# A change to a kernel

A Trainium2 kernel in raw Bass. Each change is traced through the code before it is run; then its result is given, and at the end why.

## The kernel

This version passes the check below. Parts that the changes do not touch are left out, as marked.

~~~python
from contextlib import ExitStack
import numpy as np
import concourse.bass as bass
from concourse import mybir
P = 128
ALU = mybir.AluOpType
ACT = mybir.ActivationFunctionType
AX_X = mybir.AxisListType.X
F32 = mybir.dt.float32
F32R = mybir.dt.float32r
BF16 = mybir.dt.bfloat16
U32 = mybir.dt.uint32
# ... lines 13 to 31 left out
):
    B, CH, S, D = x.shape
    E, _, F = W1.shape
    DC, SC, FC = D // P, S // P, F // P
    T = B * S
# ... lines 37 to 48 left out
    with ExitStack() as ctx:
# ... lines 50 to 53 left out
        bank = [ctx.enter_context(nc.psum_tensor(f"bank{i}", [P, 512], F32)) for i in range(8)]
# ... lines 55 to 76 left out
        WCOLS = DC * F + FC * D
        PIECE = WCOLS // 4
        w_raw = sb("w_raw", [P, 2, WCOLS])
        w_hi = sb("w_hi", [P, 2, WCOLS], F32R)
        w_lo = sb("w_lo", [P, 2, WCOLS], F32R)
        VCOLS = D + 2
        attn_hi = w_hi[:, 1, :]
        attn_lo = w_lo[:, 1, :]
# ... lines 85 to 90 left out
        xT_hi, xT_lo = halves(0, 2, DC, S)
        yT_hi, yT_lo = halves(2 * DC * S, DC, S)
        wqk_hi, wqk_lo = halves(3 * DC * S, DC, D)
# ... lines 94 to 99 left out
        assert 2 * PIECE + BAND <= WCOLS
        band_hi, band_lo = [t[:, 0, 2 * PIECE:2 * PIECE + BAND].rearrange("p (t f n) -> p t f n", t=TAPS, f=2)
                            for t in (w_hi, w_lo)]
# ... lines 103 to 110 left out
        edges_abs = tokens_mem[:, 0:4 * D].rearrange("p (c f s) -> p c f s", c=DC, f=2)
        xT = sb("xT", [P, 2, DC, S])
# ... lines 113 to 143 left out
        onehots = sb("onehots", [P, B + 1, E], BF16)
# ... lines 145 to 156 left out
        def hidden_halves(n):
            if n >= FC * (E - 1) + 2:
                c = slice((n % FC) * CAP, (n % FC + 1) * CAP)
                return w_hi[:, E % 2, c], w_lo[:, E % 2, c]
# ... lines 161 to 204 left out
        edges_ready = sem("edges_ready")
        xT_ready = sem("xT_ready")
# ... lines 207 to 214 left out
        xT_hi_ready = sem("xT_hi_ready")
        xT_lo_ready = sem("xT_lo_ready")
# ... lines 217 to 220 left out
        scores_done = sem("scores_done")
# ... lines 222 to 242 left out
        w_hi_ready = sem("w_hi_ready")
        w_lo_ready = sem("w_lo_ready")
# ... lines 245 to 259 left out
        AHEAD_CONV, AHEAD_GRAY = 2, 3
        L = B - 1
        SPLIT_AT, SPLIT_EARLY = 4, 2
# ... lines 263 to 265 left out
        def _(sp):
# ... lines 267 to 271 left out
            def load_first(e):
                if e >= 2:
                    sp.wait_ge(w_lo_ready, 4 * (e - 1))
                sp.dma_start(w_raw[:, e % 2, 0:DC * F].rearrange("p (c f) -> p c f", c=DC),
                             W1[e].rearrange("(c p) f -> p c f", p=P)).then_inc(w_in[e % 2], 16)
            def load_second(e):
                sp.dma_start(w_raw[:, e % 2, DC * F:WCOLS].rearrange("p (c d) -> p c d", c=FC),
# ... lines 279 to 300 left out
            for i in range(B + 2):
# ... lines 302 to 308 left out
                if i + AHEAD_GRAY + 2 < B:
                    load_picture(i + AHEAD_GRAY + 2)
            for i in range(TR):
                sp.wait_ge(rows_out[i], 16 * SC * len(range(i, B, TR)))
# ... lines 313 to 322 left out
            for i in range(2):
                sp.wait_ge(lone_out[i], 16 * (B // 2))
                sp.wait_ge(z_out[i], 16 * NS * (E // 2))
        @block.gpsimd
        def _(pool):
            steps = [0]
            def step(ins):
                steps[0] += 1
                ins.then_inc(pool_step, 1)
            def settle():
                pool.wait_ge(pool_step, steps[0])
            def link(ins):
                step(ins)
                settle()
            link(pool.memset(tap_mask[:, :, :], 0.0))
            for dy in range(TAPS):
                pool.affine_select(out=tap_mask[:, dy], in_=tap_mask[:, dy],
                                   compare_op=ALU.not_equal, fill=1.0, base=TAPS - dy,
                                   pattern=[[-1, SPAN]], channel_multiplier=1).then_inc(mask_ready, 1)
            for half in (gray_hi, gray_lo):
                step(pool.memset(half[:, :, :, 0:1].bitcast(F32), 0.0))
                step(pool.memset(half[:, :, :, PAD_COLS - 1:PAD_COLS].bitcast(F32), 0.0))
            settle()
            link(pool.memset(ident[:, :], 0.0))
            pool.affine_select(out=ident[:, :], in_=ident[:, :], compare_op=ALU.not_equal, fill=1.0,
                               base=0, pattern=[[-1, P]], channel_multiplier=1).then_inc(pool_const, 1)
            link(pool.memset(blank[:, :], 0.0))
            pool.memset(blank[:, D + 1:D + 2].bitcast(U32), NOWHERE).then_inc(pool_const, 1)
            step(pool.memset(causal[:, :], 0.0))
            step(pool.memset(tri[:, :], 1.0))
            step(pool.memset(ones[:, :], 1.0))
            step(pool.memset(onehots[:, 0, :], 0.0))
            step(pool.memset(ymv[:, :, :], 1.0))
            settle()
            step(pool.affine_select(out=causal[:, S - P:S], in_=causal[:, S - P:S], compare_op=ALU.is_ge,
                                    fill=MASKED, base=0, pattern=[[-1, P]], channel_multiplier=1))
            step(pool.affine_select(out=tri[:, :], in_=tri[:, :], compare_op=ALU.is_ge, fill=0.0,
                                    base=0, pattern=[[1, P]], channel_multiplier=-1))
            step(pool.iota(rank[:, :, :], pattern=[[0, SC], [-1, E]], base=E, channel_multiplier=0,
                           allow_small_or_imprecise_dtypes=True))
# ... lines 363 to 378 stand in the diff
                    pool.wait_ge(t_ready, SC * (b - 1))
                link(pool.tensor_tensor(rstd[:, b % 2], ve[:, :], minus_half[:, 0:SC], ALU.pow))
                pool.tensor_tensor(nmr[:, b % 2], nmean[:, :], rstd[:, b % 2], ALU.mult).then_inc(rstd_ready, 1)
            def number_rows(b):
                if b >= TR:
                    pool.wait_ge(rows_out[b % TR], 16 * SC * (b // TR))
                step(pool.tensor_copy(trow[:, b % TR, :, D + 1:D + 2].bitcast(U32),
                                      token_id[:, SC * b:SC * b + SC].unsqueeze(2)))
            def scale_lone(b):
                link(pool.tensor_tensor(v2[:, :], rstd[:, b % 2], rstd[:, b % 2], ALU.mult))
                link(pool.tensor_tensor(v2n[:, :], v2[:, :], mv[:, :, 1], ALU.mult))
                link(pool.tensor_scalar(v2e[:, :], v2n[:, :], 1.0, EPS / 4, ALU.mult, ALU.add))
                if b >= 2:
                    pool.wait_ge(lone_ready, b - 1)
                pool.tensor_tensor(lone_scale[:, b % 2], v2e[:, :], minus_half[:, 0:SC], ALU.pow
                                   ).then_inc(lone_scale_ready, 1)
            def exp_bias(b):
                pool.wait_ge(nmax_ready, SC * (b + 1))
                pool.wait_ge(rowc_ready, b + 1)
                if b >= 1:
                    pool.wait_ge(probs_ready, b)
                link(pool.tensor_tensor(nfull[:, :], nmax[:, :], rowc[:, :], ALU.subtract))
                pool.tensor_tensor(nbias[:, :], nfull[:, :], rowc[:, :], ALU.add).then_inc(nbias_ready, 1)
            def scatter(b):
                pool.wait_ge(slot_ready, b + 1)
                pool.wait_ge(factor_ready, b + 1)
                settle()
                if b == 0:
                    pool.wait_ge(blanked, 16 * BLANKS)
                for s in range(SC):
                    pool.indirect_dma_start(
# ... lines 410 to 437 stand in the diff
            scale_lone(L - 1)
            number_rows(L)
            scale_rows(L)
            scale_lone(L)
            scatter(L - 2)
            scatter(L - 1)
            scatter(L)
            def scale_out(e):
                pool.wait_ge(yvar_ready, e + 1)
                if e >= 2:
                    pool.wait_ge(z_ready, e - 1)
                link(pool.tensor_tensor(yrstd[:, e % 2], yve[:, :], minus_half[:, 0:NS], ALU.pow))
                pool.tensor_tensor(ynmr[:, e % 2], ynmean[:, :], yrstd[:, e % 2], ALU.mult).then_inc(yrstd_ready, 1)
            def scatter_tile(e, j):
                n = SLOTS[j][1]
                pool.indirect_dma_start(
                    out_rows, bass.IndirectOffsetOnAxis(ap=ein[0:n, e, j, D + 1:D + 2].bitcast(U32), axis=0),
                    z[0:n, e % 2, j, :], None, bounds_check=T - 1, oob_is_err=False
                ).then_inc(z_out[e % 2], 16)
            def scatter_out(e):
                if e == 0:
                    for i in range(2):
                        pool.wait_ge(lone_out[i], 16 * (B // 2))
                pool.wait_ge(z_ready, e + 1)
                for j in range(NS):
                    scatter_tile(e, j)
            for e in range(E - 1):
                scale_out(e)
                if e < E - 2:
                    scatter_out(e)
            def scale_last(j):
                e, c = E - 1, slice(j, j + 1)
                pool.wait_ge(yvar_ready, E + j)
                link(pool.tensor_tensor(yrstd[:, e % 2, c], yve[:, c], minus_half[:, c], ALU.pow))
                pool.tensor_tensor(ynmr[:, e % 2, c], ynmean[:, c], yrstd[:, e % 2, c], ALU.mult
                                   ).then_inc(yrstd_ready, 1)
            scale_last(0)
            scatter_out(E - 2)
            for j in range(NS):
                if j + 1 < NS:
# ... lines 478 to 481 left out
        def _(act):
# ... lines 483 to 495 left out
            def edges(b):
                if b >= 1:
                    act.wait_ge(xT_ready, b)
                for c in range(DC):
                    act.wait_ge(conv_done, DC * b + c + 1)
                    act.activation(edges_abs[:, c].rearrange("p f s -> p (f s)"), bank[c][:, :], ACT.Abs
                                   ).then_inc(edges_ready, 1)
            def tokens_high(b):
                act.wait_ge(xT_ready, b + 1)
                if b >= 2:
                    act.wait_ge(scores_done, b - 1)
                act.activation(xT_hi[:, b % 2], xT[:, b % 2], ACT.Copy).then_inc(xT_hi_ready, 1)
            def project_keys(b):
                act.wait_ge(y_done, b + 1)
                if b >= 1:
                    act.wait_ge(scores_done, b)
# ... lines 512 to 557 left out
                                         scale=lone_scale[:, b % 2, s:s + 1])
                ins.then_inc(lone_ready, 1)
            def t_t(b):
                act.wait_ge(tT_done, b + 1)
                if b >= 1:
                    act.wait_ge(logits_done, b)
                act.activation(tT[:, :, :].rearrange("p c s -> p (c s)"), bank[2][:, :], ACT.Copy
                               ).then_inc(tT_ready, 1)
            def route_exp(b):
                act.wait_ge(lsub_ready, b + 1)
                act.activation(lexp[:, :, :], lsub[:, :, :], ACT.Exp).then_inc(lexp_ready, 1)
            def split_high(n):
                e, k = divmod(n, 4)
                c = slice(k * PIECE, (k + 1) * PIECE)
                act.wait_ge(w_in[e % 2], 32 * (e // 2 + 1))
                if e >= 2:
                    act.wait_ge(h_used, FC * (e - 1))
                act.activation(w_hi[:, e % 2, c], w_raw[:, e % 2, c], ACT.Copy).then_inc(w_hi_ready, 1)
            act.dma_start(taps[:, :], bass.AP(scharr.tensor, 0, [[0, 1], [1, TAP_COLS]])).then_inc(taps_in, 16)
            act.wait_ge(scaled_ready, 1)
            act.wait_ge(mask_ready, 1)
            for dx in range(TAPS):
                for f in range(2):
                    tap = f * TAPS * TAPS + dx
                    ins = act.activation(band[:, dx, f, :], tap_mask[:, 0], ACT.Copy, scale=half_taps[:, tap:tap + 1])
                ins.then_inc(part_ready, 1)
            act.wait_ge(first_pix, 16)
            act.activation(red[:, 0, 0], pix[:, 0, 0, 0], ACT.Copy, scale=GRAY[0]).then_inc(first_red, 1)
            act.wait_ge(pix_in[0], 16)
            act.activation(red[:, 0, 1], pix[:, 0, 0, 1], ACT.Copy, scale=GRAY[0]).then_inc(red_ready, 1)
            band_high()
            gray_high(0)
            scale_red(1)
            gray_high(1)
            edges(0)
            act.wait_ge(setup_mm, 1)
            for c in range(DC):
                ins = act.activation(wvT_hi[:, c, 0:D], bank[2][:, c * D:(c + 1) * D], ACT.Copy)
            ins.then_inc(wv_hi_ready, 1)
            tokens_high(0)
# ... lines 598 to 604 stand in the diff
                    t_t(i - 2)
# ... lines 606 to 613 stand in the diff
                if 0 <= i - SPLIT_AT < SPLIT_EARLY:
                    split_high(i - SPLIT_AT)
                if i == 0:
                    scale_red(AHEAD_GRAY)
                elif i + AHEAD_GRAY < B:
                    scale_red(i + AHEAD_GRAY)
                project_values(i)
                row_constant(i)
                if i >= 1:
                    norm_rows(i - 1)
                if i == L - 1:
                    project_keys(L)
                probs(i)
                if i + AHEAD_GRAY < B:
                    gray_high(i + AHEAD_GRAY)
                if i + AHEAD_CONV < B:
                    edges(i + AHEAD_CONV)
            t_t(L - 2)
            project_values(L)
            row_constant(L)
            prob_t(L - 1)
            probs(L)
            prob_t(L)
            norm_lone(L - 2)
            norm_rows(L - 1)
            t_t(L - 1)
            route_exp(L - 2)
            norm_rows(L)
            route_exp(L - 1)
            t_t(L)
            norm_lone(L - 1)
            route_exp(L)
            norm_lone(L)
            for n in range(SPLIT_EARLY, 4):
                split_high(n)
            def ein_t(e):
                if e >= 2:
                    act.wait_ge(h_done, FC * (e - 1))
                for c, b in enumerate((3, 7)):
                    act.wait_ge(einT_done, DC * e + c + 1)
                    act.activation(einT_hi[:, e % 2, c, :], bank[b][:, 0:CAP], ACT.Copy).then_inc(einT_hi_ready, 1)
# ... lines 655 to 669 left out
            def norm_out(e):
# ... lines 671 to 673 left out
                for j, (_, n) in enumerate(SLOTS):
# ... lines 675 to 696 left out
            for j, (_, n) in enumerate(SLOTS):
# ... lines 698 to 702 left out
        def _(dve):
# ... lines 704 to 712 left out
            def make_gray(b):
                dve.wait_ge(red_ready, b + 1)
                link(dve.scalar_tensor_tensor(red[:, b % 2], pix[:, b % 2, 1], GRAY[1], red[:, b % 2],
                                              ALU.mult, ALU.add))
                dve.scalar_tensor_tensor(red[:, b % 2], pix[:, b % 2, 2], GRAY[2], red[:, b % 2],
                                         ALU.mult, ALU.add).then_inc(gray_ready, 1)
            def gray_low(b):
                dve.wait_ge(gray_hi_ready, b + 1)
                dve.tensor_tensor(gray_lo[:, b % 2, :, 1:D + 1], red[:, b % 2],
                                  gray_hi[:, b % 2, :, 1:D + 1].bitcast(F32), ALU.subtract).then_inc(gray_lo_ready, 1)
            def make_band(dx):
                dve.wait_ge(part_ready, dx + 1)
                for dy in range(1, TAPS):
                    for f in range(2):
                        tap = (f * TAPS + dy) * TAPS + dx
                        ins = dve.scalar_tensor_tensor(band[:, dx, f, :], tap_mask[:, dy], half_taps[:, tap:tap + 1],
                                                       band[:, dx, f, :], ALU.mult, ALU.add)
                        if dx < TAPS - 1 or dy < TAPS - 1:
                            step(ins)
                        else:
                            ins.then_inc(band_ready, 1)
                    if dy < TAPS - 1:
                        settle()
            dve.memset(one_row[:, :], 1.0).then_inc(row_ready, 1)
            dve.wait_ge(taps_spread, 1)
            dve.tensor_scalar(half_taps[:, :], bank[4][:, 0:TAP_COLS], 0.5, None, ALU.mult).then_inc(scaled_ready, 1)
            dve.wait_ge(mask_ready, TAPS)
            dve.wait_ge(scaled_ready, 1)
            for dx in range(TAPS):
                make_band(dx)
            dve.wait_ge(pool_const, 1)
            dve.wait_ge(first_red, 1)
            link(dve.scalar_tensor_tensor(red[:, 0, 0], pix[:, 0, 1, 0], GRAY[1], red[:, 0, 0], ALU.mult, ALU.add))
            step(dve.scalar_tensor_tensor(red[:, 0, 0], pix[:, 0, 2, 0], GRAY[2], red[:, 0, 0], ALU.mult, ALU.add))
            dve.wait_ge(red_ready, 1)
            link(dve.scalar_tensor_tensor(red[:, 0, 1], pix[:, 0, 1, 1], GRAY[1], red[:, 0, 1], ALU.mult, ALU.add))
            dve.scalar_tensor_tensor(red[:, 0, 1], pix[:, 0, 2, 1], GRAY[2], red[:, 0, 1],
                                     ALU.mult, ALU.add).then_inc(gray_ready, 1)
            gray_low(0)
            dve.wait_ge(band_hi_ready, 1)
            dve.tensor_tensor(band_lo[:, :, :, :], band[:, :, :, :], band_hi[:, :, :, :].bitcast(F32), ALU.subtract
# ... lines 754 to 759 stand in the diff
                if b == 0 and s == 0:
                    dve.wait_ge(consts_in, 32)
                ins = dve.tensor_tensor(xb[:, b % 2, s, :], bank[2][:, s * D:(s + 1) * D], bvb[:, :], ALU.add)
                step(ins) if s < SC - 1 else ins.then_inc(xb_ready, 1)
            def keys_low(b):
                dve.wait_ge(yT_hi_ready, b + 1)
                for c in range(DC):
                    ins = dve.scalar_tensor_tensor(yT_lo[:, c, :], bank[3][:, c * S:(c + 1) * S],
                                                   key_bias[:, c:c + 1], yT_hi[:, c, :].bitcast(F32),
                                                   ALU.add, ALU.subtract)
                    if c < DC - 1:
                        step(ins)
                ins.then_inc(yT_ready, 1)
            def softmax_max(b):
                dve.wait_ge(scores_done, b + 1)
                if b >= 1:
                    dve.wait_ge(probs_ready, b)
                for s in range(SC):
                    n = (s + 1) * P
                    dve.tensor_tensor_reduce(score[:, s, 0:n], bank[6][:, s * S:s * S + n],
                                             causal[:, S - n:S], -SCALE, -MASKED, ALU.add, ALU.min,
                                             nmax[:, s:s + 1]).then_inc(nmax_ready, 1)
            def softmax_sum(b):
                dve.wait_ge(probs_ready, b + 1)
                step(dve.reciprocal(rinv[:, b % 2, :], psumr[:, b % 2, :]))
            def attend(b):
                dve.wait_ge(attn_done, b + 1)
                settle()
                dve.wait_ge(xb_ready, b + 1)
                if b >= 2:
                    dve.wait_ge(t_ready, SC * (b - 1))
                for s in range(SC):
                    dve.scalar_tensor_tensor(resid[:, b % 2, s, :], bank[5][:, s * D:(s + 1) * D],
                                             rinv[:, b % 2, s:s + 1], xb[:, b % 2, s, :], ALU.mult, ALU.add
                                             ).then_inc(resid_ready, 1)
                for s in range(SC):
                    dve.wait_ge(resid_ready, SC * b + s + 1)
                    step(dve.bn_stats(stats[:, s, :], resid[:, b % 2, s, :]))
                if b >= 1:
                    dve.wait_ge(lone_scale_ready, b)
# ... lines 800 to 804 left out
                dve.tensor_scalar(ve[:, :], mv[:, :, 1], EPS, None, ALU.add).then_inc(var_ready, 1)
            def route(b):
                dve.wait_ge(logits_done, b + 1)
                logits = route_bank(b)[:, LOGITS:LOGITS + SC * E].rearrange("p (s e) -> p s e", e=E)
                link(dve.tensor_reduce(lmax[:, :], logits, AX_X, ALU.max))
                peak = lmax[:, :].unsqueeze(2).broadcast_to([P, SC, E])
                step(dve.tensor_tensor(hit[:, :, :], logits, peak, ALU.is_equal))
                dve.tensor_tensor(lsub[:, :, :], logits, peak, ALU.subtract).then_inc(lsub_ready, 1)
                settle()
                link(dve.tensor_tensor(hrank[:, :, :], hit[:, :, :], rank[:, :, :], ALU.mult))
                link(dve.tensor_reduce(best[:, b % 2], hrank[:, :, :], AX_X, ALU.max))
                dve.tensor_tensor(onehot[:, b % 2], rank[:, :, :],
                                  best[:, b % 2].unsqueeze(2).broadcast_to([P, SC, E]), ALU.is_equal
                                  ).then_inc(onehot_ready, 1)
            def tally(b):
                dve.wait_ge(onehot_ready, b + 1)
                link(dve.tensor_tensor(onehots[:, b + 1, :], onehots[:, b, :], onehot[:, b % 2, 0, :], ALU.add))
                link(dve.tensor_tensor(onehots[:, b + 1, :], onehots[:, b + 1, :], onehot[:, b % 2, 1, :],
                                       ALU.add))
            def factor(b):
                dve.wait_ge(lexp_ready, b + 1)
                link(dve.tensor_reduce(lsum[:, :], lexp[:, :, :], AX_X, ALU.add))
                dve.reciprocal(trow[:, b % TR, :, D], lsum[:, :]).then_inc(factor_ready, 1)
            def assign(b):
                dve.wait_ge(count_done, b + 1)
                dve.wait_ge(onehot_ready, b + 1)
                count = route_bank(b)[:, COUNTS:COUNTS + SC * E].rearrange("p (s e) -> p s e", e=E)
                step(dve.tensor_tensor(mine[:, :, :], onehot[:, b % 2], count, ALU.mult))
                step(dve.tensor_scalar(base[:, :], best[:, b % 2], -float(CAP), float(E * CAP - 1),
                                       ALU.mult, ALU.add))
                settle()
                link(dve.tensor_reduce(place[:, :], mine[:, :, :], AX_X, ALU.add))
                step(dve.tensor_scalar(over[:, :], place[:, :], float(CAP), float(NOWHERE), ALU.is_gt, ALU.mult))
                step(dve.tensor_tensor(basep[:, :], base[:, :], place[:, :], ALU.add))
                settle()
                if b >= TR:
                    dve.wait_ge(rows_out[b % TR], 16 * SC * (b // TR))
                dve.tensor_tensor(slot[:, b % TR, :], basep[:, :], over[:, :], ALU.add).then_inc(slot_ready, 1)
            dve.wait_ge(setup_mm, 2)
            link(dve.tensor_copy(wqk_hi.rearrange("p a b -> p (a b)"), bank[3][:, :]))
            dve.tensor_tensor(wqk_lo.rearrange("p a b -> p (a b)"), bank[3][:, :],
                              wqk_hi.bitcast(F32).rearrange("p a b -> p (a b)"), ALU.subtract
                              ).then_inc(setup_ev, 1)
            dve.wait_ge(wv_hi_ready, 1)
# ... lines 849 to 860 stand in the diff
            step(dve.tensor_copy(key_bias[:, :], bank[4][:, 0:DC]))
            step(dve.tensor_scalar(bias_dot[:, :], bank[4][:, 2 * DC:2 * DC + 1], SCALE, None, ALU.mult))
            settle()
            dve.tensor_tensor(wvT_lo[:, :, D:VCOLS], biases, wvT_hi[:, :, D:VCOLS].bitcast(F32),
                              ALU.subtract).then_inc(setup_ev, 1)
# ... lines 866 to 873 stand in the diff
                    attend(i - 1)
                if i >= 2:
                    factor(i - 2)
                    tally(i - 2)
                residual_in(i, 0)
                residual_in(i, 1)
                softmax_max(i)
                if i == L - 1:
                    keys_low(L)
                if i >= 2:
                    assign(i - 2)
                if i + AHEAD_GRAY < B:
                    make_gray(i + AHEAD_GRAY)
# ... lines 887 to 892 stand in the diff
            attend(L - 1)
            softmax_sum(L)
            attend(L)
            route(L - 2)
            tally(L - 2)
            factor(L - 2)
            route(L - 1)
            tally(L - 1)
            assign(L - 2)
            factor(L - 1)
            assign(L - 1)
# ... lines 904 to 915 stand in the diff
                    ins = dve.tensor_tensor(einT_lo[:, e % 2, c, :], bank[b][:, 0:CAP],
                                            einT_hi[:, e % 2, c, :].bitcast(F32), ALU.subtract)
                    ins.then_inc(einT_ready, 1)
            def hidden(e, j):
                n = FC * e + j
                dve.wait_ge(h_hi_ready, n + 1)
                hi, lo = hidden_halves(n)
                dve.scalar_tensor_tensor(lo, bank[n % 2][:, 0:CAP], 0.0, hi.bitcast(F32), ALU.max, ALU.subtract
                                         ).then_inc(h_ready, 1)
            def expert_out(e):
                if e >= 2:
                    dve.wait_ge(z_ready, e - 1)
                dve.wait_ge(turned, e + 1)
                for j, (_, n) in enumerate(SLOTS):
                    at, o = TURNED[j]
                    dve.scalar_tensor_tensor(y[0:n, e % 2, j, :], bank[at][0:n, o:o + D],
                                             ein[0:n, e, j, D:D + 1], ein[0:n, e, j, 0:D],
                                             ALU.mult, ALU.add).then_inc(y_ready, 1)
            def expert_stats(e):
                for j, (_, n) in enumerate(SLOTS):
                    dve.wait_ge(y_ready, NS * e + j + 1)
                    step(dve.bn_stats(ystats[0:n, j, :], y[0:n, e % 2, j, :]))
            def expert_var(e):
                if e >= 1:
                    dve.wait_ge(yrstd_ready, e)
                settle()
                for j, (_, n) in enumerate(SLOTS):
                    step(dve.bn_aggr(ymv[0:n, j, :], ystats[0:n, j, :]))
                settle()
# ... lines 945 to 951 stand in the diff
            for e in range(E):
                for j in range(FC):
                    hidden(e, j)
                    if e >= 1:
                        if j in (0, 1):
                            split_low(4 * e + 2 + j)
                        if j == 3:
                            expert_out(e - 1)
                        if j == (7 if e < E - 1 else 4):
                            expert_stats(e - 1)
                        if j == (7 if e < E - 1 else 5):
                            expert_var(e - 1)
                    if e + 1 < E:
                        if j in (4, 6):
                            split_low(4 * (e + 1) + (j - 4) // 2)
                        if j == 5:
                            ein_t(e + 1)
            e = E - 1
            dve.wait_ge(yrstd_ready, e)
            for j, (_, n) in enumerate(SLOTS):
                dve.wait_ge(last_done, j + 1)
                dve.scalar_tensor_tensor(y[0:n, e % 2, j, :], bank[LAST_BANKS[j]][0:n, 0:D],
                                         ein[0:n, e, j, D:D + 1], ein[0:n, e, j, 0:D],
                                         ALU.mult, ALU.add).then_inc(y_ready, 1)
                dve.wait_ge(y_ready, NS * e + j + 1)
                link(dve.bn_stats(ystats[0:n, j, :], y[0:n, e % 2, j, :]))
                link(dve.bn_aggr(ymv[0:n, j, :], ystats[0:n, j, :]))
                step(dve.tensor_scalar(ynmean[:, j:j + 1], ymv[:, j, 0:1], -1.0, None, ALU.mult))
                dve.tensor_scalar(yve[:, j:j + 1], ymv[:, j, 1:2], EPS, None, ALU.add).then_inc(yvar_ready, 1)
                settle()
        @block.tensor
        def _(pe):
            def product(to, a, b, first, last):
                (ah, al), (bh, bl) = a, b
                pe.matmul(to, ah, bh, start=first, stop=False)
                pe.matmul(to, ah, bl, start=False, stop=False)
                return pe.matmul(to, al, bh, start=False, stop=last)
            def setup():
                pe.wait_ge(attn_w_in, 16 * 3)
                pe.wait_ge(pool_const, 1)
# ... lines 992 to 1016 left out
            def convolve(b):
                pe.wait_ge(gray_hi_ready, b + 1)
                for c in range(DC):
                    if b >= 1:
                        pe.wait_ge(edges_ready, DC * (b - 1) + c + 1)
# ... lines 1022 to 1034 left out
            def project_keys(b):
                pe.wait_ge(xT_lo_ready, b + 1)
                if b >= 1:
                    pe.wait_ge(rowc_ready, b)
                for c in range(DC):
                    for k in range(DC):
                        w = slice(c * P, (c + 1) * P)
                        ins = product(bank[3][:, c * S:(c + 1) * S], (wqk_hi[:, k, w], wqk_lo[:, k, w]),
                                      (xT_hi[:, b % 2, k, :], xT_lo[:, b % 2, k, :]), k == 0, k == DC - 1)
                ins.then_inc(y_done, 1)
            def tokens_as_rows(b):
                if b >= 2:
                    pe.wait_ge(tT_ready, b - 1)
                for s in range(SC):
                    for c in range(DC):
                        ins = pe.transpose(bank[2][:, s * D + c * P:s * D + (c + 1) * P],
                                           xT[:, b % 2, c, s * P:(s + 1) * P], ident[:, :])
                ins.then_inc(xnat_done, 1)
            def project_values(b):
                pe.wait_ge(yT_ready, b + 1)
                for s, (at, o) in enumerate(((3, 0), (4, VALUES))):
# ... lines 1056 to 1061 left out
                    t = slice(s * P, (s + 1) * P)
                    for k in range(DC):
                        ins = product(bank[at][:, o:o + VCOLS], (xT_hi[:, b % 2, k, t], xT_lo[:, b % 2, k, t]),
                                      (wvT_hi[:, k, :], wvT_lo[:, k, :]), k == 0, k == DC - 1)
                ins.then_inc(v_done, 1)
            def scores(b):
                if b >= 1:
                    pe.wait_ge(nmax_ready, SC * b)
                for s in range(SC):
                    n = (s + 1) * P
                    for k in range(DC):
                        q = slice(s * P, (s + 1) * P)
                        ins = product(bank[6][:, s * S:s * S + n], (yT_hi[:, k, q], yT_lo[:, k, q]),
                                      (xT_hi[:, b % 2, k, 0:n], xT_lo[:, b % 2, k, 0:n]), k == 0, k == DC - 1)
                ins.then_inc(scores_done, 1)
# ... lines 1077 to 1080 left out
                pe.transpose(bank[7][:, 2 * P:3 * P], prob[:, 1, P:2 * P], ident[:, :]).then_inc(pT_done, 1)
            def attend(b):
                pe.wait_ge(probT_ready, b + 1)
                if b >= 1:
                    pe.wait_ge(resid_ready, SC * b)
                pe.matmul(bank[5][:, 0:D], probT[:, 0:P], val[:, b % 2, 0, :], start=True, stop=True)
                pe.matmul(bank[5][:, D:2 * D], probT[:, P:2 * P], val[:, b % 2, 0, :], start=True, stop=False)
                pe.matmul(bank[5][:, D:2 * D], probT[:, 2 * P:3 * P], val[:, b % 2, 1, :], start=False, stop=True
                          ).then_inc(attn_done, 1)
            def turn(b):
                pe.wait_ge(t_ready, SC * (b + 1))
                pe.wait_ge(xb_ready, min(b + 2, B))
                for c in range(DC):
                    for s in range(SC):
                        ins = pe.transpose(bank[2][:, c * S + s * P:c * S + (s + 1) * P],
                                           trow[:, b % TR, s, c * P:(c + 1) * P], ident[:, :])
                ins.then_inc(tT_done, 1)
            def logits(b):
                if b == 0:
                    pe.wait_ge(consts_in, 32)
                pe.wait_ge(tT_ready, b + 1)
                if b >= L - 1:
                    pe.wait_ge(edges_ready, DC * B)
                else:
                    if b >= 1:
                        pe.wait_ge(slot_ready, b)
                    pe.wait_ge(rowc_ready, b + 2 if b < L - 2 else B)
                for s in range(SC):
                    for k in range(DC):
                        o = LOGITS + s * E
                        ins = pe.matmul(route_bank(b)[:, o:o + E], tT[:, k, s * P:(s + 1) * P], wr[:, k, :],
                                        start=(k == 0), stop=(k == DC - 1))
                ins.then_inc(logits_done, 1)
            def count(b):
                pe.wait_ge(onehot_ready, b + 1)
                if b < L - 1:
                    pe.wait_ge(rowc_ready, min(b + 3, B))
                o, acc = COUNTS, route_bank(b)
                pe.matmul(acc[:, o:o + E], ones[:, :], onehots[:, b, :], start=True, stop=False)
                pe.matmul(acc[:, o:o + E], tri[:, :], onehot[:, b % 2, 0, :], start=False, stop=True)
                pe.matmul(acc[:, o + E:o + 2 * E], ones[:, :], onehots[:, b, :], start=True, stop=False)
# ... lines 1122 to 1127 stand in the diff
            convolve(0)
            setup()
            setup_biases()
            convolve(1)
            pe.wait_ge(setup_ev, 1)
            project_keys(0)
            for i in range(L):
                if i >= 1:
                    prob_t(i - 1)
                if 1 <= i:
                    project_keys(i)
                tokens_as_rows(i)
                if i >= 2:
                    logits(i - 2)
                if i >= 1:
                    attend(i - 1)
                project_values(i)
                scores(i)
                if i >= 2:
                    count(i - 2)
                if i + AHEAD_CONV < B:
                    convolve(i + AHEAD_CONV)
                if i == L - 1:
                    project_keys(L)
                if i >= 1:
                    turn(i - 1)
            project_values(L)
            scores(L)
            prob_t(L - 1)
            tokens_as_rows(L)
            attend(L - 1)
# ... lines 1159 to 1164 stand in the diff
            turn(L)
# ... lines 1166 to 1171 stand in the diff
                    pe.wait_ge(einT_ready, DC * e)
                for c, b in enumerate((3, 7)):
                    for j, (o, n) in enumerate(SLOTS):
                        ins = pe.transpose(bank[b][:, o:o + n], ein[0:n, e, j, c * P:(c + 1) * P],
                                           ident[0:n, 0:n])
                    ins.then_inc(einT_done, 1)
            def hidden(e, j):
                n = FC * e + j
                if j == 0:
                    pe.wait_ge(w_lo_ready, 4 * e + 2)
                if n >= 2:
                    pe.wait_ge(h_ready, n - 1)
                for k in range(DC):
                    if j == 0:
                        pe.wait_ge(einT_ready, DC * e + k + 1)
                    w = slice(k * F + j * P, k * F + (j + 1) * P)
                    ins = product(bank[n % 2][:, 0:CAP], (w_hi[:, e % 2, w], w_lo[:, e % 2, w]),
                                  (einT_hi[:, e % 2, k, :], einT_lo[:, e % 2, k, :]), k == 0, k == DC - 1)
                ins.then_inc(h_done, 1)
            def wait_hidden(e, j):
                pe.wait_ge(h_ready, FC * e + j + 1)
                if j % 4 == 0:
                    pe.wait_ge(w_lo_ready, 4 * e + 3 + j // 4)
            def halves_of_hidden(n, cols):
                return [half[:, cols] for half in hidden_halves(n)]
            def halves_of_second(e, first, end):
                return w_hi[:, e % 2, first:end], w_lo[:, e % 2, first:end]
            def expert_out(e, j):
                n = FC * e + j
                wait_hidden(e, j)
                w = DC * F + j * D
                for c in range(DC):
                    if j == 0 and e >= 1:
                        pe.wait_ge(sum_ready, DC * (e - 1) + c + 1)
                    ins = product(bank[SUM_BANKS[c]][:, 0:CAP], halves_of_second(e, w + c * P, w + (c + 1) * P),
                                  halves_of_hidden(n, slice(0, CAP)), j == 0, j == FC - 1)
                    if j == FC - 1 and c < DC - 1:
                        ins.then_inc(chunk_done, 1)
                ins.then_inc(h_used, 1)
            def turn_out(e):
# ... lines 1212 to 1220 left out
            def last_tile(i, j):
                o, m = SLOTS[i]
                w = DC * F + j * D
                ins = product(bank[LAST_BANKS[i]][0:m, 0:D], halves_of_hidden(FC * (E - 1) + j, slice(o, o + m)),
# ... lines 1225 to 1269 left out
~~~

## The check

Each version is built for the chip and then run in the instruction-level simulator with its race detector on. The run must end, and the outputs must be finite and agree with the reference within bounds. A version can fail by a data race, a semaphore race, a deadlock, NaN or inf, wrong values, a read of memory that it has not written, or a refusal by the build. The simulator fills memory that was never written with NaN and refuses most reads of bytes that still belong to an earlier tile.

## Change 1, to the kernel above

~~~diff
--- before.py
+++ after.py
@@ -363,16 +363,6 @@
             step(pool.iota(token_id[:, :], pattern=[[P, T // P]], base=0, channel_multiplier=1))
             settle()
             pool.memset(minus_half[:, 0:4], -0.5).then_inc(pool_const, 1)
-            def tokens(b):
-                pool.wait_ge(edges_ready, DC * (b + 1))
-                if b >= 2:
-                    pool.wait_ge(scores_done, b - 1)
-                pool.tensor_tensor(xT[:, b % 2], edges_abs[:, :, 0, :], edges_abs[:, :, 1, :], ALU.add
-                                   ).then_inc(xT_ready, 1)
-            def tokens_low(b):
-                pool.wait_ge(xT_hi_ready, b + 1)
-                pool.tensor_tensor(xT_lo[:, b % 2], xT[:, b % 2], xT_hi[:, b % 2].bitcast(F32), ALU.subtract
-                                   ).then_inc(xT_lo_ready, 1)
             def scale_rows(b):
                 pool.wait_ge(var_ready, b + 1)
                 if b >= 2:
@@ -410,28 +400,15 @@
                         dispatched, bass.IndirectOffsetOnAxis(ap=slot[:, b % TR, s:s + 1], axis=0),
                         trow[:, b % TR, s, :], None, bounds_check=E * CAP - 1, oob_is_err=False
                     ).then_inc(rows_out[b % TR], 16)
-            def split_low(n):
-                e, k = divmod(n, 4)
-                c = slice(k * PIECE, (k + 1) * PIECE)
-                pool.wait_ge(w_hi_ready, n + 1)
-                pool.tensor_tensor(w_lo[:, e % 2, c], w_raw[:, e % 2, c], w_hi[:, e % 2, c].bitcast(F32),
-                                   ALU.subtract).then_inc(w_lo_ready, 1)
-            tokens(1)
-            tokens_low(1)
             for i in range(L):
                 if i >= 1:
                     number_rows(i - 1)
-                    tokens_low(i + 1)
                     scale_rows(i - 1)
                 exp_bias(i)
                 if i >= 1:
                     scale_lone(i - 1)
                 if i >= 2:
                     scatter(i - 2)
-                if i + AHEAD_CONV < B:
-                    tokens(i + AHEAD_CONV)
-                if 0 <= i - SPLIT_AT < SPLIT_EARLY:
-                    split_low(i - SPLIT_AT)
             number_rows(L - 1)
             exp_bias(L)
             scale_rows(L - 1)
@@ -598,7 +575,6 @@
             scale_red(2)
             gray_high(2)
             edges(1)
-            tokens_high(1)
             act.wait_ge(setup_ev, 2)
             for i in range(L):
                 if i >= 2:
@@ -606,8 +582,7 @@
                 if i >= 1:
                     prob_t(i - 1)
                 project_keys(i)
-                if i >= 1:
-                    tokens_high(i + 1)
+                tokens_high(i + 1)
                 if i >= 2:
                     norm_lone(i - 2)
                     route_exp(i - 2)
@@ -754,6 +729,22 @@
                               ).then_inc(band_lo_ready, 1)
             make_gray(1)
             gray_low(1)
+            def tokens(b):
+                dve.wait_ge(edges_ready, DC * (b + 1))
+                if b >= 2:
+                    dve.wait_ge(scores_done, b - 1)
+                dve.tensor_tensor(xT[:, b % 2], edges_abs[:, :, 0, :], edges_abs[:, :, 1, :], ALU.add
+                                  ).then_inc(xT_ready, 1)
+            def tokens_low(b):
+                dve.wait_ge(xT_hi_ready, b + 1)
+                dve.tensor_tensor(xT_lo[:, b % 2], xT[:, b % 2], xT_hi[:, b % 2].bitcast(F32), ALU.subtract
+                                  ).then_inc(xT_lo_ready, 1)
+            def split_low(n):
+                e, k = divmod(n, 4)
+                c = slice(k * PIECE, (k + 1) * PIECE)
+                dve.wait_ge(w_hi_ready, n + 1)
+                dve.tensor_tensor(w_lo[:, e % 2, c], w_raw[:, e % 2, c], w_hi[:, e % 2, c].bitcast(F32),
+                                  ALU.subtract).then_inc(w_lo_ready, 1)
             def residual_in(b, s):
                 if s == 0:
                     dve.wait_ge(xnat_done, b + 1)
@@ -849,12 +840,8 @@
             for c in range(DC):
                 step(dve.tensor_tensor(wvT_lo[:, c, 0:D], bank[2][:, c * D:(c + 1) * D],
                                        wvT_hi[:, c, 0:D].bitcast(F32), ALU.subtract))
-            dve.wait_ge(edges_ready, DC)
-            dve.tensor_tensor(xT[:, 0], edges_abs[:, :, 0, :], edges_abs[:, :, 1, :], ALU.add
-                              ).then_inc(xT_ready, 1)
-            dve.wait_ge(xT_hi_ready, 1)
-            dve.tensor_tensor(xT_lo[:, 0], xT[:, 0], xT_hi[:, 0].bitcast(F32), ALU.subtract
-                              ).then_inc(xT_lo_ready, 1)
+            tokens(0)
+            tokens_low(0)
             dve.wait_ge(setup_mm, 3)
             biases = bank[4][:, DC:2 * DC].unsqueeze(2).broadcast_to([P, DC, VCOLS - D])
             step(dve.tensor_copy(wvT_hi[:, :, D:VCOLS], biases))
@@ -866,8 +853,10 @@
             make_gray(2)
             gray_low(2)
             dve.wait_ge(pool_const, 3)
+            tokens(1)
             for i in range(L):
                 keys_low(i)
+                tokens_low(i + 1)
                 if i >= 2:
                     route(i - 2)
                 if i >= 1:
@@ -887,6 +876,10 @@
                 softmax_sum(i)
                 if i + AHEAD_GRAY < B:
                     gray_low(i + AHEAD_GRAY)
+                if 0 <= i - SPLIT_AT < SPLIT_EARLY:
+                    split_low(i - SPLIT_AT)
+                if i + AHEAD_CONV < B:
+                    tokens(i + AHEAD_CONV)
             softmax_max(L)
             residual_in(L, 0)
             residual_in(L, 1)
@@ -904,12 +897,6 @@
             route(L)
             factor(L)
             assign(L)
-            def split_low(n):
-                e, k = divmod(n, 4)
-                c = slice(k * PIECE, (k + 1) * PIECE)
-                dve.wait_ge(w_hi_ready, n + 1)
-                dve.tensor_tensor(w_lo[:, e % 2, c], w_raw[:, e % 2, c], w_hi[:, e % 2, c].bitcast(F32),
-                                  ALU.subtract).then_inc(w_lo_ready, 1)
             def ein_t(e):
                 for c, b in enumerate((3, 7)):
                     dve.wait_ge(einT_hi_ready, DC * e + c + 1)
@@ -945,7 +932,6 @@
                 step(dve.tensor_scalar(ynmean[:, :], ymv[:, :, 0], -1.0, None, ALU.mult))
                 settle()
                 dve.tensor_scalar(yve[:, :], ymv[:, :, 1], EPS, None, ALU.add).then_inc(yvar_ready, 1)
-            dve.wait_ge(w_lo_ready, SPLIT_EARLY)
             for n in range(SPLIT_EARLY, 4):
                 split_low(n)
             ein_t(0)
@@ -1122,6 +1108,10 @@
                 pe.matmul(acc[:, o + E:o + 2 * E], ones[:, :], onehot[:, b % 2, 0, :], start=False, stop=False)
                 pe.matmul(acc[:, o + E:o + 2 * E], tri[:, :], onehot[:, b % 2, 1, :], start=False, stop=True
                           ).then_inc(count_done, 1)
+            def keep_warm(n):
+                for _ in range(n):
+                    pe.matmul(bank[6][:, :], wqk_hi[:, 0, 0:P], xT_hi[:, 0].rearrange("p c s -> p (c s)"),
+                              start=True, stop=True)
             pe.wait_ge(row_ready, 1)
             pe.wait_ge(taps_in, 16)
             pe.matmul(bank[4][:, 0:TAP_COLS], one_row[:, :], taps[:, :], start=True, stop=True).then_inc(taps_spread, 1)
@@ -1159,6 +1149,7 @@
             logits(L - 2)
             prob_t(L)
             attend(L)
+            keep_warm(8)
             turn(L - 1)
             logits(L - 1)
             count(L - 2)
@@ -1166,6 +1157,7 @@
             count(L - 1)
             logits(L)
             count(L)
+            keep_warm(38)
             def ein_t(e):
                 pe.wait_ge(ein_in[e], 32)
                 if e >= 1:
~~~

### Trace

1. Hunks in diff order.
- Pool loses `tokens`, `tokens_low`, `split_low` and their calls. This touches `xT`, `xT_lo`, `w_lo` and the sems `xT_ready`, `xT_lo_ready`, `w_lo_ready`.
- ACT drops the pre-loop `tokens_high(1)` and calls `tokens_high(i + 1)` for every i.
- DVE gains the three functions. `tokens(0); tokens_low(0)` replace inline code, `tokens(1)` comes before the loop, `tokens_low(i + 1)` follows `keys_low(i)`, and `split_low` and `tokens` end each trip.
- DVE's later `split_low` definition and `wait_ge(w_lo_ready, SPLIT_EARLY)` go.
- PE gains `keep_warm(8)` after `attend(L)` and `keep_warm(38)` after `count(L)`. It writes `bank[6]` and reads `wqk_hi`, `xT_hi[:, 0]`.

2. Sizes. D and S are not printed as numbers. `bank[3][:, c * S:(c + 1) * S]`, and ACT's copy of all of `bank[2][:, :]` into `tT` as `p (c s)`, give DC·S = 512. With D = DC·P and SC·P = S, the fit is DC = 2, S = 256. B is not printed; the slots (b % 2) and the lone waits `B // 2` suggest an even B. B = 8, L = 7 is used for the hand run.

3. Start-up. ACT: `edges(0)`, the `wvT_hi` copies, `tokens_high(0)`, which waits xT_ready 1. DVE passes wv_hi_ready 1, then `tokens(0)` waits edges_ready 2 and raises xT_ready to 1. `tokens_low(0)` waits xT_hi_ready 1. No cycle. ACT then runs `gray_high(2)`, fed by DVE `make_gray(2)`, and `edges(1)`, which needs xT_ready 1 and conv_done 4. PE issues `convolve(1)` without needing any moved work. DVE `tokens(1)` waits edges_ready 4, which is met before ACT's loop.

4. Trip i=0. Can ACT `tokens_high(1)` and DVE block each other? ACT first runs `project_keys(0)` on y_done 1; PE `project_keys(0)` needs xT_lo_ready 1 and setup_ev 1, both given. ACT then needs xT_ready 2, from `tokens(1)` before DVE's loop. DVE `keys_low(0)` needs yT_hi_ready 1, then `tokens_low(1)` needs xT_hi_ready 2, which is ACT's very next act. DVE goes on through `softmax_max(0)`, `make_gray(3)`, `softmax_sum(0)` and `gray_low(3)`. ACT reaches `gray_high(3)` and then `edges(2)` after `probs(0)`. `tokens(2)` waits edges_ready 6 and scores_done 1, and PE convolves 2 after `scores(0)`. `edges(2)` needs only xT_ready 2. The trip drains.

5. Middle trip i=4. PE `project_keys(4)` needs xT_lo_ready 5, produced by `tokens_low(4)` in trip 3. ACT `tokens_high(5)` needs xT_ready 6, from `tokens(5)` at the end of DVE's trip 3, and scores_done 4, from PE trip 3. `tokens_low(5)` stands before `route(2)`, while ACT's `tokens_high(5)` stands before `route_exp(2)`, so neither waits on the other's later work. `split_low(0)` waits w_hi_ready 1, and ACT issues `split_high(0)` earlier in its trip, before `probs(4)`. DVE already needs probs_ready 5 in `softmax_sum(4)`, so this adds no new cycle.

6. Last trips. i=5: `tokens(7)` waits edges_ready 16 and scores_done 6. i=6: `tokens_low(7)` waits xT_hi_ready 8, with ACT `tokens_high(7)` following `project_keys(6)`. PE `project_keys(7)` needs xT_lo_ready 8 and comes late in its trip 6. `tokens(8)` is guarded by `i + AHEAD_CONV < B`. Totals: xT_ready 8, xT_lo_ready 8, each b produced once.

7. Are reused slots ordered? `tokens(b)` overwrites `xT[:, b % 2]`. PE's `tokens_as_rows(b-2)` precedes `scores(b-2)`, and scores_done ≥ b-1 covers it. The ACT read for b-2 is behind xT_hi_ready, then xT_lo_ready, then the same scores. `edges(b)` overwrites `edges_abs` only after xT_ready b. DVE's own xT write-then-read is not left to queue order, which the Trainium skill's VectorE page calls unsafe: xT_ready goes to ACT, and xT_hi_ready comes back. `xT_lo(b)` over the PE reads of b-2 is covered through `tokens_high(b)`'s `act.wait_ge(scores_done, b - 1)`.

8. Waits removed from Pool. `exp_bias` keeps nmax_ready, rowc_ready and probs_ready; `scale_rows` keeps var_ready and its t_ready reuse wait; `scatter` keeps slot_ready, factor_ready and `settle`. `number_rows` writes only the `trow` id column, guarded by rows_out for b ≥ TR. The removed calls never used `step`, so `steps[0]` still matches pool_step. The placement of `trow` is left out; `exp_bias(0)` still precedes the first write.

9. `w_lo_ready` now has DVE as sole producer, with n = 0, 1 in the loop and 2, 3 after it, then experts in order. The dropped wait separated two producers; one in-order producer needs none. Early pieces cover columns 0 to 2·PIECE of slot 0, and the band starts at `2 * PIECE`. Operands are legal: SBUF tensors on DVE with an F32R result, the same form as `gray_low`.

10. `keep_warm` operands: stationary F32R [128,128], moving [128,512], output one whole fp32 bank of 512 columns. Legal. Each has `start=True, stop=True`; is a group open in bank 6? `scores(L)` closed its groups earlier in PE order, and no other group there is printed as open.

11. Does `keep_warm(8)` race with `softmax_max(L)` reading bank 6? PE's `attend(L)` waits `probT_ready, b + 1` = 8. That comes from ACT `prob_t(7)`, behind `probs(7)`, whose bias is Pool's `nbias`, made after `pool.wait_ge(nmax_ready, SC * (b + 1))` = 16. Both reads have finished. The ACT bodies of `prob_t` and `probs` are left out, but this chain also carries the bias itself. `route_bank` is left out too. For b ≥ L-1 `logits` waits edges_ready, the release of banks 0 and 1; for earlier b it waits rowc_ready, pointing to bank 4. Nothing printed points to bank 6.

12. Is the data read by `keep_warm(38)` still alive? `xT_hi` and `wqk_hi` lie in `w_hi[:, 1]`. Slot 0 of `xT_hi` was last written for b = 6 and `tokens_high(7)` writes slot 1, so both are initialized and stable. The threat is `split_high(4)` and onward, which writes `w_hi[:, 1]` and for e = 1 waits only on w_in. Its ACT call is in omitted lines. Printed ACT code ends at `split_high(2)`, `(3)`, slot 0 only, then defines `ein_t`. If the call follows ACT `ein_t(0)`, `act.wait_ge(einT_done, ...)` orders it after PE `ein_t(0)`, which PE issues after all 38 matmuls. The TensorE page states that matmuls complete in program order. DVE's matching `split_low(4)` sits at e=0, j=4, which suits a late call. Unseen, so some risk stays.

13. Later users of bank 6 are written by PE after the warm matmuls and read behind PE completion sems, so unread warm values cannot reach a result.

14. No fault follows from the printed lines. The moved work keeps its waits and forms no cycle. The riskiest new access is `keep_warm(38)` reading `w_hi[:, 1]`, closed by the einT_done wait if the omitted split comes after it; bank 6 is closed by `pe.wait_ge(probT_ready, b + 1)`. The forecast is a pass.

Verdict before the run: it passes the check (chance of passing: 84 in 100).

### Result

The version passed the check. It also gave the right result on a Trainium2 chip.

## Why change 1 passed

A near version deadlocked:

~~~text
DeadlockException: Deadlock detected!
simulate(): machine quiescent with 8 timeline(s) still parked — deadlock:
  Core 0: DVE waits for ACT, ACT waits for DVE.
  Core 0: DVE is stuck at I-1373 (TensorScalarPtr, kernel.py:760): yT_hi_ready (Sem156) is 0 and must be >= 1. ACT I-590 (Activation, kernel.py:490) would add 1, but comes 3 instructions after I-586, where ACT is stuck; 7 more instructions would add to it.
  Core 0: ACT is stuck at I-586 (Activation, kernel.py:484): xT_ready (Sem145) is 1 and must be >= 2. DVE I-1389 (TensorTensor, kernel.py:738) would add 1, but comes 12 instructions after I-1373, where DVE is stuck; 6 more instructions would add to it.
[cut]
~~~

From that version to this one:

~~~diff
--- before.py
+++ after.py
@@ -576,5 +576,4 @@
             gray_high(2)
             edges(1)
-            tokens_high(1)
             act.wait_ge(setup_ev, 2)
             for i in range(L):
@@ -584,6 +583,5 @@
                     prob_t(i - 1)
                 project_keys(i)
-                if i >= 1:
-                    tokens_high(i + 1)
+                tokens_high(i + 1)
                 if i >= 2:
                     norm_lone(i - 2)
@@ -856,8 +854,8 @@
             gray_low(2)
             dve.wait_ge(pool_const, 3)
+            tokens(1)
             for i in range(L):
                 keys_low(i)
-                if i >= 1:
-                    tokens_low(i + 1)
+                tokens_low(i + 1)
                 if i >= 2:
                     route(i - 2)
@@ -877,7 +875,4 @@
                     make_gray(i + AHEAD_GRAY)
                 softmax_sum(i)
-                if i == 0:
-                    tokens(1)
-                    tokens_low(1)
                 if i + AHEAD_GRAY < B:
                     gray_low(i + AHEAD_GRAY)
@@ -1114,4 +1109,8 @@
                 pe.matmul(acc[:, o + E:o + 2 * E], tri[:, :], onehot[:, b % 2, 1, :], start=False, stop=True
                           ).then_inc(count_done, 1)
+            def keep_warm(n):
+                for _ in range(n):
+                    pe.matmul(bank[6][:, :], wqk_hi[:, 0, 0:P], xT_hi[:, 0].rearrange("p c s -> p (c s)"),
+                              start=True, stop=True)
             pe.wait_ge(row_ready, 1)
             pe.wait_ge(taps_in, 16)
@@ -1151,4 +1150,5 @@
             prob_t(L)
             attend(L)
+            keep_warm(8)
             turn(L - 1)
             logits(L - 1)
@@ -1158,4 +1158,5 @@
             logits(L)
             count(L)
+            keep_warm(38)
             def ein_t(e):
                 pe.wait_ge(ein_in[e], 32)
~~~

The easiest break was the loop between DVE and ACT at the start of trip 0. ACT's `tokens_high(1)` waits for `xT_ready` 2, which only DVE's `tokens(1)` gives.

In the near version ACT called `tokens_high(1)` before its loop, while DVE ran `tokens(1)` late in trip 0, after `softmax_sum(0)` and so behind `keys_low(0)`. `keys_low(0)` waits for `yT_hi_ready` 1, and ACT gives that only in its own loop. The message shows both ends: DVE parked at I-1373 with `yT_hi_ready` 0, ACT at I-586 with `xT_ready` 1.

Here `tokens(1)` stands before DVE's loop. It needs `edges_ready` 4, which ACT's `edges(0)` and `edges(1)` supply before ACT's loop, so `xT_ready` reaches 2 with no help from `keys_low(0)`. `tokens_low(1)` follows `keys_low(0)`, and ACT issues `tokens_high(1)` right after `project_keys(0)`.

Moving only `tokens_high(1)` would not have been enough (not run): `tokens(1)` also stood behind `softmax_sum(0)`, which waits for `probs_ready` 1, and ACT's `probs(0)` comes after `tokens_high(1)`. The deciding rule comes from the code: each engine passes its waits in order, so a producer must not stand behind a wait that its own consumer feeds only after its wait for that producer.

`keep_warm(8)` overwrites bank 6 only after `pe.wait_ge(probT_ready, b + 1)` in `attend(L)`, downstream of `softmax_max(L)` through `nmax_ready` 16.

The trace in hindsight. The forecast was right. Steps 3 and 4 decided it: `tokens(1)` needs only `edges_ready` 4 before the loop, and ACT's `tokens_high(1)` follows `project_keys(0)`. One sentence of step 4 is false: `edges(2)` needs not only `xT_ready` 2 but also `conv_done` 5 and 6, from the `convolve(2)` named just before it; the conclusion of the step stands.

The assumed B = 8 agrees with the near message: `yT_hi_ready` has one pending increment plus 7 more, and `xT_ready` has 1 done, one pending and 6 more.

Steps 8, 10, 11, 12 and 13 rested partly on left-out lines: the placement of `trow`, other users of bank 6, the bodies of `probs`, `prob_t` and `route_bank`, and ACT's call of `split_high(4)`. The pass shows no race reported there in the simulator. The chip run gave the right result but does not by itself prove that ordering.

To carry over. When producer work moves between engines that also wait on each other in a loop, trace the first trip in both instruction orders and check that no producer stands behind a wait that its consumer feeds only after waiting for that producer. For a warm-up matmul into a used PSUM bank, find the wait that proves the bank's last reader has finished.
